# A change to a kernel

A Trainium2 kernel in raw Bass. Each change is traced through the code before it is run; then its result is given, and at the end why.

## The inputs

From the reference program:

~~~python
kernel_name = 'mk_gnn_preln_d4_gnn_r32_641c8f'
~~~

The reference program's inputs, by name, type and shape:

~~~text
x: float32 [3125, 96]
src: int32 [100000]
dst: int32 [100000]
edge_attr_32: float32 [100000, 32]
edge_attr_96: float32 [100000, 96]
edge_weight: float32 [100000]
L0_gnn_W: float32 [96, 96]
L0_gnn_bias: float32 [96]
L0_gnn_gamma: float32 [96]
L0_gnn_beta: float32 [96]
L1_gnn_W0: float32 [96, 96]
L1_gnn_b0: float32 [96]
L1_gnn_g0: float32 [96]
L1_gnn_be0: float32 [96]
L1_gnn_W1: float32 [96, 96]
L1_gnn_b1: float32 [96]
L1_gnn_g1: float32 [96]
L1_gnn_be1: float32 [96]
L2_gnn_mW1: float32 [128, 96]
L2_gnn_mb1: float32 [96]
L2_gnn_mW2: float32 [96, 96]
L2_gnn_mb2: float32 [96]
L2_gnn_gW1: float32 [128, 96]
L2_gnn_gb1: float32 [96]
L2_gnn_gW2: float32 [96, 1]
L2_gnn_gb2: float32 [1]
L2_gnn_uW1: float32 [192, 96]
L2_gnn_ub1: float32 [96]
L2_gnn_uW2: float32 [96, 96]
L2_gnn_ub2: float32 [96]
L2_gnn_ln_g: float32 [96]
L2_gnn_ln_b: float32 [96]
L3_gnn_W_pre: float32 [96, 96]
L3_gnn_b_pre: float32 [96]
L3_gnn_W1: float32 [96, 96]
L3_gnn_b1: float32 [96]
L3_gnn_W2: float32 [96, 96]
L3_gnn_b2: float32 [96]
~~~

## The kernel

This version passes the check below. Parts that the changes do not touch are left out, as marked.

~~~python
from contextlib import ExitStack, contextmanager
import concourse.bass as bass
from concourse import mybir
F32 = mybir.dt.float32
F16 = mybir.dt.float16
BF16 = mybir.dt.bfloat16
I32 = mybir.dt.int32
ALU = mybir.AluOpType
ACT = mybir.ActivationFunctionType
AX = mybir.AxisListType
P = 128
J = 8
GROUP = P * J
WIN = 40
BANK = 512
EPS = 1e-5
PER_BANK = 5
TURNS = 4
CHUNK = 500
SCATTER_BANK = 4
PARTS = 3
def node_split(n_nodes):
# ... lines 23 to 26 left out
def program(nc, D, out):
    N, F = D["x"].shape
    PN, C = node_split(N)
    G = D["src"].shape[0]
    PAIRS = G // 2
    F1 = F + 1
    ROUNDS = -(-N // WIN)
    assert C % PER_BANK == 0 and C <= 7 * TURNS and N + WIN <= 8 * BANK and F == 96
    BANKS = C // PER_BANK
    TBANKS = -(-C // TURNS)
    CB = -(-C // 3)
    BLOCK_BANKS = [(c, min(CB, C - c)) for c in range(0, C, CB)]
    BLOCK = C * WIN
    assert CB * WIN <= BANK and BLOCK <= 2048
    STEP = max(k for k in range(1, BANK // WIN + 1) if PAIRS % k == 0)
    STEPS = G // STEP
    assert STEPS % 2 == 0
    CHUNKS = [(k, min(CHUNK, N - k)) for k in range(0, N, CHUNK)]
    table = nc.dram_tensor("table", (N, F), F32, kind="Internal").ap()
    blocks = nc.dram_tensor("blocks", (G, PN, BLOCK), F16, kind="Internal").ap()
    table2 = nc.dram_tensor("table2", (N, 2 * F), F32, kind="Internal").ap()
    ctx = ExitStack()
    with ctx:
        def sb(name, shape, dt=F32):
            return ctx.enter_context(nc.sbuf_tensor(name, shape, dt))
        x = sb("x", [PN, C, F])
        h = sb("h", [PN, C, F])
        t = sb("t", [PN, C, F])
        sq = sb("sq", [PN, C, F])
        store = sb("store", [P, C * 2 * F])
        pre = store[0:PN, :].rearrange("p (c f) -> p c f", c=C)
        hot_cd = store[:, 0:J * BLOCK // 2].bitcast(F16).rearrange("p (j m) -> p j m", j=J)
        parts = store[0:PN, 0:PARTS * C * F // 2].bitcast(BF16).rearrange("p (k c f) -> p k c f", k=PARTS, c=C)
        stat = sb("stat", [PN, C])
        var = sb("var", [PN, C])
        std = sb("std", [PN, C])
        rstd = sb("rstd", [PN, C])
        deg = sb("deg", [PN, C])
        dis = sb("dis", [PN, C])
        featT = sb("featT", [F1, N])
        aggT = sb("aggT", [F1, N + WIN])
        hidT = sb("hidT", [F1, N])
# ... lines 69 to 96 left out
        ident = sb("ident", [P, P])
# ... lines 98 to 105 left out
        def vector_rows(name, parts=PN):
            tile_, src_ = row_consts(name, D[name].shape[0], parts)
            loads.append((tile_[:], src_))
            return tile_
        def vector_column(name):
            n = D[name].shape[0]
            tile_ = sb("col_" + name, [n, 1])
            loads.append((tile_[:], D[name].rearrange("(f a) -> f a", a=1)))
            return tile_
        def matrix(name, *parts):
            width = sum(D[w].shape[1] for w, _ in parts)
            with_bias = any(b for _, b in parts)
            tile_ = sb(name, [F1 if with_bias else F, width])
            at = 0
            for w, b in parts:
                n = D[w].shape[1]
                loads.append((tile_[0:F, at:at + n], D[w][0:F, :]))
                if b:
                    loads.append((tile_[F:F1, at:at + n], D[b].rearrange("(a f) -> a f", a=1)))
                at += n
            return tile_
        L0_bias, L0_gamma, L0_beta = (vector_rows("L0_gnn_" + k) for k in ("bias", "gamma", "beta"))
        L1_b = [vector_rows(f"L1_gnn_b{k}") for k in range(2)]
        L1_g = [vector_rows(f"L1_gnn_g{k}") for k in range(2)]
        L1_be = [vector_rows(f"L1_gnn_be{k}") for k in range(2)]
        L2_ub2, L2_g, L2_b = (vector_rows("L2_gnn_" + k) for k in ("ub2", "ln_g", "ln_b"))
        L2_ub1 = vector_column("L2_gnn_ub1")
        L3_b1 = vector_column("L3_gnn_b1")
        W0 = sb("W0", [F1, F1])
# ... lines 135 to 139 left out
        W2u_a = sb("W2u_a", [F, F])
        loads.append((W2u_x[:], D["L2_gnn_uW1"][0:F, :]))
        loads.append((W2u_a[:], D["L2_gnn_uW1"][F:2 * F, :]))
        W2u2 = matrix("W2u2", ("L2_gnn_uW2", None))
        W3pre = matrix("W3pre", ("L3_gnn_W_pre", "L3_gnn_b_pre"))
        W3a = matrix("W3a", ("L3_gnn_W1", None))
        W3b = matrix("W3b", ("L3_gnn_W2", "L3_gnn_b2"))
        ED = D["L2_gnn_mW1"].shape[0] - F
        Q = P // ED
# ... lines 149 to 158 left out
        ps = ctx.enter_context(nc.psum_tensor("ps", [P, 8, BANK], F32))
        def by_tile(T, rows_):
            return T[0:rows_, 0:N].rearrange("f (p c) -> f c p", c=C)
        def banks(width):
            return ps[0:PN, 0:BANKS, 0:PER_BANK * width].rearrange("p b (k m) -> p b k m", m=width)
        def in_banks(T):
            return T.rearrange("p (b k) m -> p b k m", k=PER_BANK)
        def bank_rows(T):
            return T[:].unsqueeze(1).unsqueeze(1).to_broadcast([PN, BANKS, PER_BANK, F])
        def node_rows(T):
            return T[:].unsqueeze(1).to_broadcast([PN, C, F])
        def per_node(T, width=F):
            return T[:].unsqueeze(2).to_broadcast([PN, C, width])
        @contextmanager
        def signals(*names):
            with ExitStack() as s:
                sems = [s.enter_context(nc.semaphore(n)) for n in names]
                yield sems
                for one in sems:
                    nc.sync.sem_clear(one)
                nc.all_engine_barrier(sem_only=True)
        def linker(engine, sem):
            count = [0]
            def link(ins):
                count[0] += 1
                ins.then_inc(sem, 1)
                engine.wait_ge(sem, count[0])
            return link
        def center_scale(dve, link, src, dst, var_ready, std_ready, k):
            link(nc.vector.tensor_reduce(stat[:], src[:], AX.X, ALU.add))
            link(nc.vector.tensor_scalar(stat[:], stat[:], -1.0 / F, None, ALU.mult))
            link(nc.vector.tensor_tensor(dst[:], src[:], per_node(stat), ALU.add))
            link(nc.vector.tensor_tensor(sq[:], dst[:], dst[:], ALU.mult))
            link(nc.vector.tensor_reduce(var[:], sq[:], AX.X, ALU.add))
            nc.vector.tensor_scalar(var[:], var[:], 1.0 / F, EPS, ALU.mult, ALU.add).then_inc(var_ready, 1)
            dve.wait_ge(std_ready, k + 1)
            link(nc.vector.reciprocal(rstd[:], std[:]))
            link(nc.vector.tensor_tensor(dst[:], dst[:], per_node(rstd), ALU.mult))
        def root(act, var_ready, std_ready, k):
            act.wait_ge(var_ready, k + 1)
            nc.scalar.activation(std[:], var[:], ACT.Sqrt).then_inc(std_ready, 1)
        def project(pe, T, rows_, W, width, done):
            tiles = by_tile(T, rows_)
            for c in range(C):
                at = (c % PER_BANK) * width
                mm = pe.matmul(ps[0:PN, c // PER_BANK, at:at + width], tiles[:, c, :], W[0:rows_, 0:width],
                               start=True, stop=True)
            mm.then_inc(done, 1)
        def turn(pe, T, done):
            for c in range(C):
                at = (c % TURNS) * PN
                mm = pe.transpose(ps[0:F, c // TURNS, at:at + PN], T[:, c, :], ident[0:PN, 0:PN])
                if c % TURNS == TURNS - 1 or c == C - 1:
                    mm.then_inc(done, 1)
        def turned(k):
            n = min(TURNS, C - TURNS * k)
            return ps[0:F, k, 0:n * PN].rearrange("f (k p) -> f k p", p=PN)
        def turned_home(T, k):
            return by_tile(T, F)[:, TURNS * k:min(C, TURNS * (k + 1)), :]
        def first_window():
            nc.vector.tensor_copy(iota_r[:], iota[:])
            nc.vector.tensor_copy(base_r[:], base_f[0:1, :])
            nc.vector.tensor_copy(base_i[:], base_f[0:1, :])
        with signals("s_x", "s_dst", "s_loads", "s_zero", "s_const", "s_steps", "s_var", "s_std", "s_h", "s_w0",
                     "s_dstf", "s_base", "s_rel", "s_bad", "s_spread", "s_fine", "s_hgb", "s_src") as S:
            (x_in, dst_in, loaded, zeroed, consts, steps, var_ready, std_ready, h_ready, w0_zero,
             dstf_ready, base_ready, rel_done, bad_ready, spread_ready, stored, hgb, src_in) = S
            with nc.Block() as block:
                @block.sync
                def _(sp):
                    sp.dma_start(x[:], D["x"].rearrange("(p c) f -> p c f", c=C)).then_inc(x_in, 16)
                    sp.dma_start(dst_i[:], D["dst"]).then_inc(dst_in, 16)
                    sp.dma_start(src_i[:], D["src_cols"]).then_inc(src_in, 16)
                    sp.dma_start(wgt[:], D["edge_weight"]).then_inc(loaded, 16)
                    sp.wait_ge(w0_zero, 1)
                    for to, fro in loads:
                        with nc.allow_non_contiguous_dma(reason="columns of biases"):
                            sp.dma_start(to, fro).then_inc(loaded, 16)
                    sp.wait_ge(h_ready, 1)
                    sp.dma_start(table.rearrange("(p c) f -> p c f", c=C), h[:]).then_inc(stored, 16)
                    sp.wait_ge(stored, 16)
                    sp.wait_ge(loaded, 16 * (len(loads) + 1))
                @block.gpsimd
                def _(pool):
                    link = linker(pool, zeroed)
                    link(nc.gpsimd.memset(W0[:], 0.0))
                    nc.gpsimd.memset(W0[F:F1, F:F1], 1.0).then_inc(w0_zero, 1)
                    pool.wait_ge(w0_zero, 1)
                    link(nc.gpsimd.memset(ident[:], 0.0))
                    link(nc.gpsimd.affine_select(out=ident[:], in_=ident[:], compare_op=ALU.not_equal, fill=1.0,
# ... lines 249 to 264 left out
                def _(pe):
                    pe.wait_ge(consts, 1)
                    pe.wait_ge(dstf_ready, 1)
                    pe.matmul(ps[:, 0, 0:G], ones[0:1, :],
                              dst_f[0:1, :].rearrange("p (g j) -> p g j", j=J)[:, :, 0],
                              start=True, stop=True).then_inc(base_ready, 1)
                    pe.wait_ge(bad_ready, 1)
                    pe.matmul(ps[:, 1, 0:1], ones[:], bad_sum[:], start=True, stop=True).then_inc(spread_ready, 1)
                @block.scalar
                def _(act):
                    root(act, var_ready, std_ready, 0)
                @block.vector
                def _(dve):
                    link = linker(dve, steps)
                    dve.wait_ge(x_in, 16)
                    center_scale(dve, link, x, h, var_ready, std_ready, 0)
                    nc.vector.tensor_scalar(h[:], h[:], 0.0, None, ALU.max).then_inc(h_ready, 1)
                    dve.wait_ge(dst_in, 16)
                    nc.vector.tensor_copy(dst_f[:], dst_i[:]).then_inc(dstf_ready, 1)
                    dve.wait_ge(base_ready, 1)
                    dve.wait_ge(dstf_ready, 1)
                    link(nc.vector.tensor_copy(base_f[:], ps[:, 0, 0:G]))
                    grouped = rel[:].rearrange("p (g j) -> p g j", j=J)
# ... lines 288 to 292 left out
                    link(nc.vector.scalar_tensor_tensor(out=bad[:], in0=dst_f[:], scalar=0.0, in1=bad[:],
                                                        op0=ALU.is_ge, op1=ALU.mult))
                    nc.vector.tensor_reduce(bad_sum[:], bad[:], AX.X, ALU.add).then_inc(bad_ready, 1)
                    dve.wait_ge(spread_ready, 1)
                    link(nc.vector.tensor_scalar(fine[:], ps[:, 1, 0:1], 0.5, None, ALU.is_lt))
# ... lines 298 to 347 left out
                    def _(sp):
                        with sp.Fori(0, PAIRS) as i:
                            for b in range(2):
                                sp.wait_ge((scattered if layer in ("L0", "L1") else rows_used)[b], free(i))
                                sp.dma_start(idx[b][:], D["src"][bass.ds(2 * i + b, 1)].rearrange(
                                    "a p j -> (a p) j")).then_inc(idx_in[b], 16)
                                if layer == "L2":
                                    sp.wait_ge(mlp_ready[b], free(i))
                                    sp.dma_start(attr[b][:, 0:GROUP * ED // P], D["edge_attr_32"][
                                        bass.ds(2 * i + b, 1)].rearrange("a p m -> (a p) m")).then_inc(attr_in[b], 16)
                                if layer == "L3":
                                    sp.wait_ge(rows_used[b], free(i))
                                    sp.dma_start(attr[b][:], D["edge_attr_96"][
                                        bass.ds(2 * i + b, 1)].rearrange("a p m -> (a p) m")).then_inc(attr_in[b], 16)
# ... lines 362 to 576 left out
        def block_pass():
            names = ["blocks_in", "multiplied"]
            with signals(*[f"s_{n}{b}" for n in names for b in range(2)], "s_summed") as S:
                blocks_in, multiplied, summed = S[0:2], S[2:4], S[4]
                with nc.Block() as block:
                    @block.sync
                    def _(sp):
                        with sp.Fori(0, STEPS // 2) as i:
                            for b in range(2):
                                sp.wait_ge(multiplied[b], i + 1)
                                sp.dma_start(step_blocks[b][:], blocks[bass.ds((2 * i + b) * STEP, STEP)].rearrange(
                                    "g p m -> p g m")).then_inc(blocks_in[b], 16)
# ... lines 589 to 606 left out
                    def _(dve):
                        dve.sem_inc(summed, 2 * STEP)
                        with dve.Fori(0, STEPS // 2) as i:
                            for b in range(2):
                                dve.wait_ge(multiplied[b], i + 2)
                                for k in range(STEP):
                                    g = (2 * i + b) * STEP + k
                                    first = dve.value_load(base_i[0:1, bass.ds(g, 1)], min_val=0, max_val=N)
                                    home = aggT[0:F, bass.ds(first, WIN)]
                                    nc.vector.tensor_tensor(home, ps[0:F, SCATTER_BANK + b, k * WIN:(k + 1) * WIN],
                                                            home, ALU.add).then_inc(summed, 1)
                                    dve.wait_ge(summed, g + 2 * STEP + 1)
        def l1_edges():
            with nc.If(rounds < 2):
                block_pass()
            with nc.Else():
                edge_pass("L1")
        def split_table(link):
            link(nc.vector.tensor_copy(parts[:, 0], h[:]))
            link(nc.vector.tensor_tensor(t[:], h[:], parts[:, 0], ALU.subtract))
            link(nc.vector.tensor_copy(parts[:, 1], t[:]))
            link(nc.vector.tensor_tensor(t[:], t[:], parts[:, 1], ALU.subtract))
            link(nc.vector.tensor_copy(parts[:, 2], t[:]))
        def finish_layer_norm(dve, link, gamma, beta):
            link(nc.vector.tensor_tensor(t[:], t[:], node_rows(gamma), ALU.mult))
            link(nc.vector.tensor_tensor(t[:], t[:], node_rows(beta), ALU.add))
        edge_pass("L0")
        with signals("s_proj", "s_steps", "s_var", "s_std", "s_h", "s_turned", "s_deg", "s_sdeg", "s_stored") as S:
            projected, steps, var_ready, std_ready, h_ready, turn_done, deg_ready, sdeg, stored = S
            with nc.Block() as block:
                @block.tensor
                def _(pe):
                    project(pe, aggT, F1, W0, F1, projected)
                    pe.wait_ge(h_ready, 1)
                    turn(pe, h, turn_done)
                @block.scalar
                def _(act):
                    act.wait_ge(deg_ready, 1)
                    nc.scalar.activation(std[:], deg[:], ACT.Sqrt).then_inc(sdeg, 1)
                    root(act, var_ready, std_ready, 0)
                    root(act, var_ready, std_ready, 1)
                @block.vector
                def _(dve):
                    link = linker(dve, steps)
                    dve.wait_ge(projected, 1)
                    nc.vector.tensor_scalar(deg[:].rearrange("p (b k) -> p b k", k=PER_BANK), banks(F1)[:, :, :, F],
                                            1.0, None, ALU.add).then_inc(deg_ready, 1)
                    dve.wait_ge(sdeg, 1)
                    link(nc.vector.reciprocal(dis[:], std[:]))
                    link(nc.vector.tensor_tensor(in_banks(t[:]), banks(F1)[:, :, :, 0:F], bank_rows(L0_bias), ALU.add))
                    center_scale(dve, link, t, t, var_ready, std_ready, 0)
                    finish_layer_norm(dve, link, L0_gamma, L0_beta)
                    link(nc.vector.tensor_tensor(x[:], x[:], t[:], ALU.add))
                    center_scale(dve, link, x, h, var_ready, std_ready, 1)
                    link(nc.vector.tensor_scalar(h[:], h[:], 0.0, None, ALU.max))
                    nc.vector.tensor_tensor(h[:], h[:], per_node(dis), ALU.mult).then_inc(h_ready, 1)
                    dve.wait_ge(h_ready, 1)
                    for k in range(TBANKS):
                        dve.wait_ge(turn_done, k + 1)
                        nc.vector.tensor_copy(turned_home(aggT, k), turned(k))
                    split_table(link)
                    first_window()
                @block.sync
                def _(sp):
                    sp.wait_ge(h_ready, 1)
                    sp.dma_start(table.rearrange("(p c) f -> p c f", c=C), h[:]).then_inc(stored, 16)
                    sp.wait_ge(stored, 16)
        l1_edges()
        def l1_tail(dve, link, k, projected, var_ready, std_ready, z_ready, tanh_done):
            dve.wait_ge(projected, 1)
            nc_dis = dis[:].rearrange("p (b k) -> p b k", k=PER_BANK).unsqueeze(3).to_broadcast(
                [PN, BANKS, PER_BANK, F])
            link(nc.vector.tensor_tensor(in_banks(t[:]), banks(F), nc_dis, ALU.mult))
            nc.vector.tensor_tensor(t[:], t[:], node_rows(L1_b[k]), ALU.add).then_inc(z_ready, 1)
            dve.wait_ge(tanh_done, 1)
            center_scale(dve, link, h, t, var_ready, std_ready, 0)
            finish_layer_norm(dve, link, L1_g[k], L1_be[k])
        with signals("s_proj", "s_steps", "s_var", "s_std", "s_h", "s_turned", "s_z", "s_tanh", "s_stored") as S:
            projected, steps, var_ready, std_ready, h_ready, turn_done, z_ready, tanh_done, stored = S
            with nc.Block() as block:
                @block.tensor
                def _(pe):
                    project(pe, aggT, F, W1[0], F, projected)
                    pe.wait_ge(h_ready, 1)
                    turn(pe, h, turn_done)
                @block.scalar
                def _(act):
                    act.wait_ge(z_ready, 1)
                    nc.scalar.activation(h[:], t[:], ACT.Tanh).then_inc(tanh_done, 1)
                    root(act, var_ready, std_ready, 0)
                @block.vector
                def _(dve):
                    link = linker(dve, steps)
                    l1_tail(dve, link, 0, projected, var_ready, std_ready, z_ready, tanh_done)
                    nc.vector.tensor_tensor(h[:], t[:], per_node(dis), ALU.mult).then_inc(h_ready, 1)
                    dve.wait_ge(h_ready, 1)
                    for k in range(TBANKS):
                        dve.wait_ge(turn_done, k + 1)
                        nc.vector.tensor_copy(turned_home(aggT, k), turned(k))
                    split_table(link)
                    first_window()
                @block.sync
                def _(sp):
                    sp.wait_ge(h_ready, 1)
                    sp.dma_start(table.rearrange("(p c) f -> p c f", c=C), h[:]).then_inc(stored, 16)
                    sp.wait_ge(stored, 16)
        l1_edges()
        PRE_TILES = 8
        PRE_STEPS = [(k, min(PRE_TILES, C - k)) for k in range(0, C, PRE_TILES)]
        with signals("s_proj", "s_steps", "s_var", "s_std", "s_h", "s_turned", "s_z", "s_tanh", "s_feat", "s_pre",
                     "s_pret", "s_stored") as S:
            (projected, steps, var_ready, std_ready, h_ready, turn_done, z_ready, tanh_done, feat_ready, pre_done,
             pre_taken, stored) = S
            with nc.Block() as block:
                @block.tensor
                def _(pe):
                    project(pe, aggT, F, W1[1], F, projected)
                    pe.wait_ge(h_ready, 1)
                    turn(pe, h, turn_done)
                    pe.wait_ge(feat_ready, TBANKS)
                    tiles = by_tile(featT, F1)
                    for s, (c0, n) in enumerate(PRE_STEPS):
                        if s >= 2:
                            pe.wait_ge(pre_taken, s - 1)
                        for c in range(c0, c0 + n):
                            k = c - c0
                            mm = pe.matmul(ps[0:PN, 4 * (s % 2) + k // 2, (k % 2) * 2 * F:(k % 2 + 1) * 2 * F],
                                           tiles[:, c, :], W2in[:], start=True, stop=True)
                        mm.then_inc(pre_done, 1)
                @block.scalar
                def _(act):
                    act.wait_ge(z_ready, 1)
                    nc.scalar.activation(h[:], t[:], ACT.Tanh).then_inc(tanh_done, 1)
                    root(act, var_ready, std_ready, 0)
                    root(act, var_ready, std_ready, 1)
                @block.vector
                def _(dve):
                    link = linker(dve, steps)
                    l1_tail(dve, link, 1, projected, var_ready, std_ready, z_ready, tanh_done)
                    link(nc.vector.tensor_tensor(x[:], x[:], t[:], ALU.add))
                    center_scale(dve, link, x, h, var_ready, std_ready, 1)
                    nc.vector.tensor_scalar(h[:], h[:], 0.0, None, ALU.max).then_inc(h_ready, 1)
                    for k in range(TBANKS):
                        dve.wait_ge(turn_done, k + 1)
                        nc.vector.tensor_copy(turned_home(featT, k), turned(k)).then_inc(feat_ready, 1)
                    first_window()
                    nc.vector.memset(aggT[:], 0.0)
                    for s, (c0, n) in enumerate(PRE_STEPS):
                        dve.wait_ge(pre_done, s + 1)
                        for k in range(0, n, 2):
                            m = min(2, n - k)
                            last = nc.vector.tensor_copy(
                                pre[:, c0 + k:c0 + k + m, :],
                                ps[0:PN, 4 * (s % 2) + k // 2, 0:m * 2 * F].rearrange("p (k f) -> p k f", k=m))
                        last.then_inc(pre_taken, 1)
                @block.sync
                def _(sp):
                    sp.wait_ge(pre_taken, len(PRE_STEPS))
                    sp.dma_start(table2.rearrange("(p c) f -> p c f", c=C), pre[:]).then_inc(stored, 16)
                    sp.wait_ge(stored, 16)
        edge_pass("L2")
        with signals("s_agg", "s_aggt", "s_hid", "s_hidt", "s_proj", "s_steps", "s_var", "s_std", "s_h", "s_turned",
                     "s_feat", "s_pre", "s_tab", "s_stored") as S:
            (agg_done, agg_taken, hid_done, hid_taken, projected, steps, var_ready, std_ready, h_ready, turn_done,
             feat_ready, pre_done, table_ready, stored) = S
            with nc.Block() as block:
                @block.tensor
                def _(pe):
                    for n, (at, w) in enumerate(CHUNKS):
                        pe.matmul(ps[0:F, n, 0:w], W2msg[:], aggT[0:F1, at:at + w], start=True,
                                  stop=True).then_inc(agg_done, 1)
                    for n, (at, w) in enumerate(CHUNKS):
                        pe.wait_ge(agg_taken, n + 1)
                        pe.matmul(ps[0:F, n, 0:w], W2u_x[:], featT[0:F, at:at + w], start=True, stop=False)
                        pe.matmul(ps[0:F, n, 0:w], W2u_a[:], aggT[0:F, at:at + w], start=False,
                                  stop=True).then_inc(hid_done, 1)
                    pe.wait_ge(hid_taken, len(CHUNKS))
                    project(pe, hidT, F, W2u2, F, projected)
                    pe.wait_ge(h_ready, 1)
                    turn(pe, h, turn_done)
                    pe.wait_ge(feat_ready, TBANKS)
                    project(pe, featT, F1, W3pre, F, pre_done)
                @block.scalar
                def _(act):
                    for n, (at, w) in enumerate(CHUNKS):
                        act.wait_ge(hid_done, n + 1)
                        nc.scalar.activation(hidT[0:F, at:at + w], ps[0:F, n, 0:w], ACT.Gelu,
                                             bias=L2_ub1[:, 0:1]).then_inc(hid_taken, 1)
                    root(act, var_ready, std_ready, 0)
                    root(act, var_ready, std_ready, 1)
                    act.wait_ge(pre_done, 1)
                    nc.scalar.activation(in_banks(t[:]), banks(F), ACT.Gelu).then_inc(table_ready, 1)
                @block.vector
                def _(dve):
                    link = linker(dve, steps)
                    for n, (at, w) in enumerate(CHUNKS):
                        dve.wait_ge(agg_done, n + 1)
                        nc.vector.tensor_copy(aggT[0:F, at:at + w], ps[0:F, n, 0:w]).then_inc(agg_taken, 1)
                    dve.wait_ge(projected, 1)
                    link(nc.vector.tensor_tensor(in_banks(t[:]), banks(F), bank_rows(L2_ub2), ALU.add))
                    link(nc.vector.tensor_tensor(t[:], t[:], h[:], ALU.add))
                    center_scale(dve, link, t, t, var_ready, std_ready, 0)
                    finish_layer_norm(dve, link, L2_g, L2_b)
                    link(nc.vector.tensor_tensor(x[:], x[:], t[:], ALU.add))
                    center_scale(dve, link, x, h, var_ready, std_ready, 1)
                    nc.vector.tensor_scalar(h[:], h[:], 0.0, None, ALU.max).then_inc(h_ready, 1)
                    for k in range(TBANKS):
                        dve.wait_ge(turn_done, k + 1)
                        nc.vector.tensor_copy(turned_home(featT, k), turned(k)).then_inc(feat_ready, 1)
                    first_window()
                    nc.vector.memset(aggT[:], 0.0)
                @block.sync
                def _(sp):
                    sp.wait_ge(table_ready, 1)
                    sp.dma_start(table.rearrange("(p c) f -> p c f", c=C), t[:]).then_inc(stored, 16)
                    sp.wait_ge(stored, 16)
        edge_pass("L3")
        with signals("s_sum", "s_hid", "s_hidt", "s_proj", "s_xt", "s_y", "s_xd", "s_steps", "s_out", "s_stored") as S:
# ... lines 825 to 827 left out
                def _(pe):
                    for n, (at, w) in enumerate(CHUNKS):
                        pe.wait_ge(sum_ready, n + 1)
                        pe.matmul(ps[0:F, n, 0:w], W3a[:], aggT[0:F, at:at + w], start=True,
                                  stop=True).then_inc(hid_done, 1)
                    pe.wait_ge(hid_taken, len(CHUNKS))
                    project(pe, hidT, F1, W3b, F, projected)
                    pe.wait_ge(y_ready, 1)
                    project(pe, aggT, F, ident, F, x_turned)
                @block.scalar
                def _(act):
                    for n, (at, w) in enumerate(CHUNKS):
                        act.wait_ge(hid_done, n + 1)
                        nc.scalar.activation(hidT[0:F, at:at + w], ps[0:F, n, 0:w], ACT.Gelu,
                                             bias=L3_b1[:, 0:1]).then_inc(hid_taken, 1)
                    act.wait_ge(projected, 1)
                    nc.scalar.activation(in_banks(t[:]), banks(F), ACT.Gelu).then_inc(y_ready, 1)
                @block.vector
                def _(dve):
                    link = linker(dve, steps)
                    for n, (at, w) in enumerate(CHUNKS):
                        nc.vector.tensor_tensor(aggT[0:F, at:at + w], featT[0:F, at:at + w], aggT[0:F, at:at + w],
                                                ALU.add).then_inc(sum_ready, 1)
                    dve.wait_ge(y_ready, 1)
                    link(nc.vector.tensor_tensor(x[:], x[:], t[:], ALU.add))
                    dve.wait_ge(x_turned, 1)
                    nc.vector.tensor_tensor(in_banks(x[:]), banks(F), in_banks(x[:]), ALU.add).then_inc(out_ready, 1)
                @block.sync
                def _(sp):
                    sp.wait_ge(out_ready, 1)
                    sp.dma_start(out.rearrange("(p c) f -> p c f", c=C), x[:]).then_inc(stored, 16)
                    sp.wait_ge(stored, 16)
def kernel(**inputs):
# ... lines 861 to 882 left out
    for name, a in arrays.items():
        a = _np.ascontiguousarray(a)
        feeds[f"in_{name}"] = a
        D[name] = nc.dram_tensor(f"in_{name}", a.shape, _mybir.dt.from_np(a.dtype), kind="ExternalInput").ap()
    out = nc.dram_tensor("out_x", inputs["x"].shape, F32, kind="ExternalOutput").ap()
# ... lines 888 to 891 left out
~~~

## The check

Each version is built for the chip and then run in the instruction-level simulator with its race detector on. The run must end, and the outputs must be finite and agree with the reference within bounds. A version can fail by a data race, a semaphore race, a deadlock, NaN or inf, wrong values, a read of memory that it has not written, or a refusal by the build. The simulator fills memory that was never written with NaN and refuses most reads of bytes that still belong to an earlier tile. The race detector takes semaphore waits and drains, with what follows from them, as order. Queue order serves between TensorE's matmuls and transposes, except in the row-tile case below; on another engine it does not order a compute instruction's write after an earlier compute instruction's read, whatever the distance. It also counts as data races, when nothing orders them, two engines on one PSUM bank and 32-partition quadrant, reads included; two matmuls from different row tiles of one tiling mode into one bank and quadrant; and two Pool instructions in which different Q7 cores both read or both write the same 16 partitions, the cores being counted from each operand's start partition. A wait on an engine's compute instruction covers its earlier compute instructions. Most reads of SBUF or PSUM bytes last written under another tensor's name are refused, padding included.

## Change 1, to the kernel above

~~~diff
--- before.py
+++ after.py
@@ -52,12 +52,16 @@
         x = sb("x", [PN, C, F])
         h = sb("h", [PN, C, F])
         t = sb("t", [PN, C, F])
-        sq = sb("sq", [PN, C, F])
+        x_beta = sb("x_beta", [PN, C, F])
         store = sb("store", [P, C * 2 * F])
         pre = store[0:PN, :].rearrange("p (c f) -> p c f", c=C)
         hot_cd = store[:, 0:J * BLOCK // 2].bitcast(F16).rearrange("p (j m) -> p j m", j=J)
         parts = store[0:PN, 0:PARTS * C * F // 2].bitcast(BF16).rearrange("p (k c f) -> p k c f", k=PARTS, c=C)
-        stat = sb("stat", [PN, C])
+        halves = sb("halves", [PN, C, 6])
+        neg_mean = sb("neg_mean", [PN, C])
+        apart = sb("apart", [PN, C])
+        scale = sb("scale", [PN, C])
+        shift = sb("shift", [PN, C])
         var = sb("var", [PN, C])
         std = sb("std", [PN, C])
         rstd = sb("rstd", [PN, C])
@@ -128,7 +132,7 @@
         L1_b = [vector_rows(f"L1_gnn_b{k}") for k in range(2)]
         L1_g = [vector_rows(f"L1_gnn_g{k}") for k in range(2)]
         L1_be = [vector_rows(f"L1_gnn_be{k}") for k in range(2)]
-        L2_ub2, L2_g, L2_b = (vector_rows("L2_gnn_" + k) for k in ("ub2", "ln_g", "ln_b"))
+        L2_g, L2_b = (vector_rows("L2_gnn_" + k) for k in ("ln_g", "ln_b"))
         L2_ub1 = vector_column("L2_gnn_ub1")
         L3_b1 = vector_column("L3_gnn_b1")
         W0 = sb("W0", [F1, F1])
@@ -140,7 +144,7 @@
         W2u_a = sb("W2u_a", [F, F])
         loads.append((W2u_x[:], D["L2_gnn_uW1"][0:F, :]))
         loads.append((W2u_a[:], D["L2_gnn_uW1"][F:2 * F, :]))
-        W2u2 = matrix("W2u2", ("L2_gnn_uW2", None))
+        W2u2 = matrix("W2u2", ("L2_gnn_uW2", "L2_gnn_ub2"))
         W3pre = matrix("W3pre", ("L3_gnn_W_pre", "L3_gnn_b_pre"))
         W3a = matrix("W3a", ("L3_gnn_W1", None))
         W3b = matrix("W3b", ("L3_gnn_W2", "L3_gnn_b2"))
@@ -184,16 +188,45 @@
                 ins.then_inc(sem, 1)
                 engine.wait_ge(sem, count[0])
             return link
-        def center_scale(dve, link, src, dst, var_ready, std_ready, k):
-            link(nc.vector.tensor_reduce(stat[:], src[:], AX.X, ALU.add))
-            link(nc.vector.tensor_scalar(stat[:], stat[:], -1.0 / F, None, ALU.mult))
-            link(nc.vector.tensor_tensor(dst[:], src[:], per_node(stat), ALU.add))
-            link(nc.vector.tensor_tensor(sq[:], dst[:], dst[:], ALU.mult))
-            link(nc.vector.tensor_reduce(var[:], sq[:], AX.X, ALU.add))
-            nc.vector.tensor_scalar(var[:], var[:], 1.0 / F, EPS, ALU.mult, ALU.add).then_inc(var_ready, 1)
+        def statistics(dve, link, src, var_ready, std_ready, k):
+            for c in range(C):
+                last = nc.vector.bn_stats(halves[:, c, :], src(c))
+            link(last)
+            link(nc.vector.tensor_tensor(apart[:], halves[:, :, 1], halves[:, :, 4], ALU.subtract))
+            nc.vector.tensor_tensor(var[:], halves[:, :, 2], halves[:, :, 5], ALU.add)
+            link(nc.vector.scalar_tensor_tensor(out=apart[:], in0=apart[:], scalar=0.25, in1=apart[:],
+                                                op0=ALU.mult, op1=ALU.mult))
+            link(nc.vector.tensor_scalar(apart[:], apart[:], EPS, None, ALU.add))
+            nc.vector.scalar_tensor_tensor(out=var[:], in0=var[:], scalar=1.0 / F, in1=apart[:],
+                                           op0=ALU.mult, op1=ALU.add).then_inc(var_ready, 1)
+            link(nc.vector.tensor_tensor(neg_mean[:], halves[:, :, 1], halves[:, :, 4], ALU.add))
+            link(nc.vector.tensor_scalar(neg_mean[:], neg_mean[:], -0.5, None, ALU.mult))
             dve.wait_ge(std_ready, k + 1)
             link(nc.vector.reciprocal(rstd[:], std[:]))
-            link(nc.vector.tensor_tensor(dst[:], dst[:], per_node(rstd), ALU.mult))
+        def normalize(link, src, dst):
+            for c in range(C):
+                last = nc.vector.tensor_scalar(dst[:, c, :], src(c), neg_mean[:, c:c + 1], rstd[:, c:c + 1],
+                                               ALU.add, ALU.mult)
+            link(last)
+        ACT_TILES = C * 8 // 25
+        def normalize_relu(link, with_dis, scale_ready, done_):
+            if with_dis:
+                link(nc.vector.tensor_tensor(scale[:], rstd[:], dis[:], ALU.mult))
+            else:
+                link(nc.vector.tensor_copy(scale[:], rstd[:]))
+            nc.vector.tensor_tensor(shift[:], neg_mean[:], scale[:], ALU.mult).then_inc(scale_ready, 1)
+            for c in range(C - ACT_TILES):
+                last = nc.vector.tensor_scalar(h[:, c, :], x[:, c, :], neg_mean[:, c:c + 1], 0.0, ALU.add, ALU.max)
+            link(last)
+            for c in range(C - ACT_TILES):
+                last = nc.vector.tensor_scalar(h[:, c, :], h[:, c, :], scale[:, c:c + 1], None, ALU.mult)
+            last.then_inc(done_, 1)
+        def normalize_relu_act(act, scale_ready, done_):
+            act.wait_ge(scale_ready, 1)
+            for c in range(C - ACT_TILES, C):
+                last = nc.scalar.activation(h[:, c, :], x[:, c, :], ACT.Relu, bias=shift[:, c:c + 1],
+                                            scale=scale[:, c:c + 1])
+            last.then_inc(done_, 1)
         def root(act, var_ready, std_ready, k):
             act.wait_ge(var_ready, k + 1)
             nc.scalar.activation(std[:], var[:], ACT.Sqrt).then_inc(std_ready, 1)
@@ -220,9 +253,9 @@
             nc.vector.tensor_copy(base_r[:], base_f[0:1, :])
             nc.vector.tensor_copy(base_i[:], base_f[0:1, :])
         with signals("s_x", "s_dst", "s_loads", "s_zero", "s_const", "s_steps", "s_var", "s_std", "s_h", "s_w0",
-                     "s_dstf", "s_base", "s_rel", "s_bad", "s_spread", "s_fine", "s_hgb", "s_src") as S:
+                     "s_dstf", "s_base", "s_rel", "s_bad", "s_spread", "s_fine", "s_hgb", "s_src", "s_scale") as S:
             (x_in, dst_in, loaded, zeroed, consts, steps, var_ready, std_ready, h_ready, w0_zero,
-             dstf_ready, base_ready, rel_done, bad_ready, spread_ready, stored, hgb, src_in) = S
+             dstf_ready, base_ready, rel_done, bad_ready, spread_ready, stored, hgb, src_in, scale_ready) = S
             with nc.Block() as block:
                 @block.sync
                 def _(sp):
@@ -234,7 +267,7 @@
                     for to, fro in loads:
                         with nc.allow_non_contiguous_dma(reason="columns of biases"):
                             sp.dma_start(to, fro).then_inc(loaded, 16)
-                    sp.wait_ge(h_ready, 1)
+                    sp.wait_ge(h_ready, 2)
                     sp.dma_start(table.rearrange("(p c) f -> p c f", c=C), h[:]).then_inc(stored, 16)
                     sp.wait_ge(stored, 16)
                     sp.wait_ge(loaded, 16 * (len(loads) + 1))
@@ -273,12 +306,13 @@
                 @block.scalar
                 def _(act):
                     root(act, var_ready, std_ready, 0)
+                    normalize_relu_act(act, scale_ready, h_ready)
                 @block.vector
                 def _(dve):
                     link = linker(dve, steps)
                     dve.wait_ge(x_in, 16)
-                    center_scale(dve, link, x, h, var_ready, std_ready, 0)
-                    nc.vector.tensor_scalar(h[:], h[:], 0.0, None, ALU.max).then_inc(h_ready, 1)
+                    statistics(dve, link, lambda c: x[:, c, :], var_ready, std_ready, 0)
+                    normalize_relu(link, False, scale_ready, h_ready)
                     dve.wait_ge(dst_in, 16)
                     nc.vector.tensor_copy(dst_f[:], dst_i[:]).then_inc(dstf_ready, 1)
                     dve.wait_ge(base_ready, 1)
@@ -627,17 +661,24 @@
             link(nc.vector.tensor_copy(parts[:, 1], t[:]))
             link(nc.vector.tensor_tensor(t[:], t[:], parts[:, 1], ALU.subtract))
             link(nc.vector.tensor_copy(parts[:, 2], t[:]))
-        def finish_layer_norm(dve, link, gamma, beta):
-            link(nc.vector.tensor_tensor(t[:], t[:], node_rows(gamma), ALU.mult))
-            link(nc.vector.tensor_tensor(t[:], t[:], node_rows(beta), ALU.add))
+        def add_beta(beta, done_):
+            nc.gpsimd.tensor_tensor(x_beta[:], x[:], node_rows(beta), ALU.add).then_inc(done_, 1)
+        def take_turned(act, T, turn_done, done_=None):
+            for k in range(TBANKS):
+                act.wait_ge(turn_done, k + 1)
+                copied = nc.scalar.copy(turned_home(T, k), turned(k))
+                if done_ is not None:
+                    copied.then_inc(done_, 1)
         edge_pass("L0")
-        with signals("s_proj", "s_steps", "s_var", "s_std", "s_h", "s_turned", "s_deg", "s_sdeg", "s_stored") as S:
-            projected, steps, var_ready, std_ready, h_ready, turn_done, deg_ready, sdeg, stored = S
+        with signals("s_proj", "s_steps", "s_var", "s_std", "s_h", "s_turned", "s_deg", "s_sdeg",
+                     "s_beta", "s_scale", "s_stored") as S:
+            (projected, steps, var_ready, std_ready, h_ready, turn_done, deg_ready, sdeg, beta_ready, scale_ready,
+             stored) = S
             with nc.Block() as block:
                 @block.tensor
                 def _(pe):
                     project(pe, aggT, F1, W0, F1, projected)
-                    pe.wait_ge(h_ready, 1)
+                    pe.wait_ge(h_ready, 2)
                     turn(pe, h, turn_done)
                 @block.scalar
                 def _(act):
@@ -645,6 +686,11 @@
                     nc.scalar.activation(std[:], deg[:], ACT.Sqrt).then_inc(sdeg, 1)
                     root(act, var_ready, std_ready, 0)
                     root(act, var_ready, std_ready, 1)
+                    normalize_relu_act(act, scale_ready, h_ready)
+                    take_turned(act, aggT, turn_done)
+                @block.gpsimd
+                def _(pool):
+                    add_beta(L0_beta, beta_ready)
                 @block.vector
                 def _(dve):
                     link = linker(dve, steps)
@@ -654,21 +700,19 @@
                     dve.wait_ge(sdeg, 1)
                     link(nc.vector.reciprocal(dis[:], std[:]))
                     link(nc.vector.tensor_tensor(in_banks(t[:]), banks(F1)[:, :, :, 0:F], bank_rows(L0_bias), ALU.add))
-                    center_scale(dve, link, t, t, var_ready, std_ready, 0)
-                    finish_layer_norm(dve, link, L0_gamma, L0_beta)
-                    link(nc.vector.tensor_tensor(x[:], x[:], t[:], ALU.add))
-                    center_scale(dve, link, x, h, var_ready, std_ready, 1)
-                    link(nc.vector.tensor_scalar(h[:], h[:], 0.0, None, ALU.max))
-                    nc.vector.tensor_tensor(h[:], h[:], per_node(dis), ALU.mult).then_inc(h_ready, 1)
-                    dve.wait_ge(h_ready, 1)
-                    for k in range(TBANKS):
-                        dve.wait_ge(turn_done, k + 1)
-                        nc.vector.tensor_copy(turned_home(aggT, k), turned(k))
+                    statistics(dve, link, lambda c: t[:, c, :], var_ready, std_ready, 0)
+                    normalize(link, lambda c: t[:, c, :], t)
+                    link(nc.vector.tensor_tensor(t[:], t[:], node_rows(L0_gamma), ALU.mult))
+                    dve.wait_ge(beta_ready, 1)
+                    link(nc.vector.tensor_tensor(x[:], x_beta[:], t[:], ALU.add))
+                    statistics(dve, link, lambda c: x[:, c, :], var_ready, std_ready, 1)
+                    normalize_relu(link, True, scale_ready, h_ready)
+                    dve.wait_ge(h_ready, 2)
                     split_table(link)
                     first_window()
                 @block.sync
                 def _(sp):
-                    sp.wait_ge(h_ready, 1)
+                    sp.wait_ge(h_ready, 2)
                     sp.dma_start(table.rearrange("(p c) f -> p c f", c=C), h[:]).then_inc(stored, 16)
                     sp.wait_ge(stored, 16)
         l1_edges()
@@ -679,8 +723,9 @@
             link(nc.vector.tensor_tensor(in_banks(t[:]), banks(F), nc_dis, ALU.mult))
             nc.vector.tensor_tensor(t[:], t[:], node_rows(L1_b[k]), ALU.add).then_inc(z_ready, 1)
             dve.wait_ge(tanh_done, 1)
-            center_scale(dve, link, h, t, var_ready, std_ready, 0)
-            finish_layer_norm(dve, link, L1_g[k], L1_be[k])
+            statistics(dve, link, lambda c: h[:, c, :], var_ready, std_ready, 0)
+            normalize(link, lambda c: h[:, c, :], t)
+            link(nc.vector.tensor_tensor(t[:], t[:], node_rows(L1_g[k]), ALU.mult))
         with signals("s_proj", "s_steps", "s_var", "s_std", "s_h", "s_turned", "s_z", "s_tanh", "s_stored") as S:
             projected, steps, var_ready, std_ready, h_ready, turn_done, z_ready, tanh_done, stored = S
             with nc.Block() as block:
@@ -694,15 +739,14 @@
                     act.wait_ge(z_ready, 1)
                     nc.scalar.activation(h[:], t[:], ACT.Tanh).then_inc(tanh_done, 1)
                     root(act, var_ready, std_ready, 0)
+                    take_turned(act, aggT, turn_done)
                 @block.vector
                 def _(dve):
                     link = linker(dve, steps)
                     l1_tail(dve, link, 0, projected, var_ready, std_ready, z_ready, tanh_done)
+                    link(nc.vector.tensor_tensor(t[:], t[:], node_rows(L1_be[0]), ALU.add))
                     nc.vector.tensor_tensor(h[:], t[:], per_node(dis), ALU.mult).then_inc(h_ready, 1)
                     dve.wait_ge(h_ready, 1)
-                    for k in range(TBANKS):
-                        dve.wait_ge(turn_done, k + 1)
-                        nc.vector.tensor_copy(turned_home(aggT, k), turned(k))
                     split_table(link)
                     first_window()
                 @block.sync
@@ -713,21 +757,33 @@
         l1_edges()
         PRE_TILES = 8
         PRE_STEPS = [(k, min(PRE_TILES, C - k)) for k in range(0, C, PRE_TILES)]
+        def take_products(engine, copy, pre_done, pre_taken, odd):
+            for s, (c0, n) in enumerate(PRE_STEPS):
+                engine.wait_ge(pre_done, s + 1)
+                pairs = [(k, min(2, n - k)) for k in range(0, n, 2)][odd::2]
+                for k, m in pairs:
+                    last = copy(pre[:, c0 + k:c0 + k + m, :],
+                                ps[0:PN, 4 * (s % 2) + k // 2, 0:m * 2 * F].rearrange("p (k f) -> p k f", k=m))
+                if pairs:
+                    last.then_inc(pre_taken, 1)
+                else:
+                    engine.sem_inc(pre_taken, 1)
         with signals("s_proj", "s_steps", "s_var", "s_std", "s_h", "s_turned", "s_z", "s_tanh", "s_feat", "s_pre",
-                     "s_pret", "s_stored") as S:
+                     "s_even", "s_odd", "s_beta", "s_scale", "s_stored") as S:
             (projected, steps, var_ready, std_ready, h_ready, turn_done, z_ready, tanh_done, feat_ready, pre_done,
-             pre_taken, stored) = S
+             even_taken, odd_taken, beta_ready, scale_ready, stored) = S
             with nc.Block() as block:
                 @block.tensor
                 def _(pe):
                     project(pe, aggT, F, W1[1], F, projected)
-                    pe.wait_ge(h_ready, 1)
+                    pe.wait_ge(h_ready, 2)
                     turn(pe, h, turn_done)
                     pe.wait_ge(feat_ready, TBANKS)
                     tiles = by_tile(featT, F1)
                     for s, (c0, n) in enumerate(PRE_STEPS):
                         if s >= 2:
-                            pe.wait_ge(pre_taken, s - 1)
+                            pe.wait_ge(even_taken, s - 1)
+                            pe.wait_ge(odd_taken, s - 1)
                         for c in range(c0, c0 + n):
                             k = c - c0
                             mm = pe.matmul(ps[0:PN, 4 * (s % 2) + k // 2, (k % 2) * 2 * F:(k % 2 + 1) * 2 * F],
@@ -739,36 +795,35 @@
                     nc.scalar.activation(h[:], t[:], ACT.Tanh).then_inc(tanh_done, 1)
                     root(act, var_ready, std_ready, 0)
                     root(act, var_ready, std_ready, 1)
+                    normalize_relu_act(act, scale_ready, h_ready)
+                    take_turned(act, featT, turn_done, feat_ready)
+                    take_products(act, nc.scalar.copy, pre_done, odd_taken, 1)
+                @block.gpsimd
+                def _(pool):
+                    add_beta(L1_be[1], beta_ready)
+                    pool.wait_ge(projected, 1)
+                    nc.gpsimd.memset(aggT[:], 0.0)
                 @block.vector
                 def _(dve):
                     link = linker(dve, steps)
                     l1_tail(dve, link, 1, projected, var_ready, std_ready, z_ready, tanh_done)
-                    link(nc.vector.tensor_tensor(x[:], x[:], t[:], ALU.add))
-                    center_scale(dve, link, x, h, var_ready, std_ready, 1)
-                    nc.vector.tensor_scalar(h[:], h[:], 0.0, None, ALU.max).then_inc(h_ready, 1)
-                    for k in range(TBANKS):
-                        dve.wait_ge(turn_done, k + 1)
-                        nc.vector.tensor_copy(turned_home(featT, k), turned(k)).then_inc(feat_ready, 1)
+                    dve.wait_ge(beta_ready, 1)
+                    link(nc.vector.tensor_tensor(x[:], x_beta[:], t[:], ALU.add))
+                    statistics(dve, link, lambda c: x[:, c, :], var_ready, std_ready, 1)
+                    normalize_relu(link, False, scale_ready, h_ready)
                     first_window()
-                    nc.vector.memset(aggT[:], 0.0)
-                    for s, (c0, n) in enumerate(PRE_STEPS):
-                        dve.wait_ge(pre_done, s + 1)
-                        for k in range(0, n, 2):
-                            m = min(2, n - k)
-                            last = nc.vector.tensor_copy(
-                                pre[:, c0 + k:c0 + k + m, :],
-                                ps[0:PN, 4 * (s % 2) + k // 2, 0:m * 2 * F].rearrange("p (k f) -> p k f", k=m))
-                        last.then_inc(pre_taken, 1)
+                    take_products(dve, nc.vector.tensor_copy, pre_done, even_taken, 0)
                 @block.sync
                 def _(sp):
-                    sp.wait_ge(pre_taken, len(PRE_STEPS))
+                    sp.wait_ge(even_taken, len(PRE_STEPS))
+                    sp.wait_ge(odd_taken, len(PRE_STEPS))
                     sp.dma_start(table2.rearrange("(p c) f -> p c f", c=C), pre[:]).then_inc(stored, 16)
                     sp.wait_ge(stored, 16)
         edge_pass("L2")
         with signals("s_agg", "s_aggt", "s_hid", "s_hidt", "s_proj", "s_steps", "s_var", "s_std", "s_h", "s_turned",
-                     "s_feat", "s_pre", "s_tab", "s_stored") as S:
+                     "s_feat", "s_pre", "s_tab", "s_beta", "s_scale", "s_stored") as S:
             (agg_done, agg_taken, hid_done, hid_taken, projected, steps, var_ready, std_ready, h_ready, turn_done,
-             feat_ready, pre_done, table_ready, stored) = S
+             feat_ready, pre_done, table_ready, beta_ready, scale_ready, stored) = S
             with nc.Block() as block:
                 @block.tensor
                 def _(pe):
@@ -781,8 +836,14 @@
                         pe.matmul(ps[0:F, n, 0:w], W2u_a[:], aggT[0:F, at:at + w], start=False,
                                   stop=True).then_inc(hid_done, 1)
                     pe.wait_ge(hid_taken, len(CHUNKS))
-                    project(pe, hidT, F, W2u2, F, projected)
-                    pe.wait_ge(h_ready, 1)
+                    hid_tiles, feat_tiles = by_tile(hidT, F1), by_tile(featT, F)
+                    for c in range(C):
+                        at = (c % PER_BANK) * F
+                        home = ps[0:PN, c // PER_BANK, at:at + F]
+                        pe.matmul(home, hid_tiles[:, c, :], W2u2[:], start=True, stop=False)
+                        mm = pe.matmul(home, feat_tiles[:, c, :], ident[0:F, 0:F], start=False, stop=True)
+                    mm.then_inc(projected, 1)
+                    pe.wait_ge(h_ready, 2)
                     turn(pe, h, turn_done)
                     pe.wait_ge(feat_ready, TBANKS)
                     project(pe, featT, F1, W3pre, F, pre_done)
@@ -794,6 +855,8 @@
                                              bias=L2_ub1[:, 0:1]).then_inc(hid_taken, 1)
                     root(act, var_ready, std_ready, 0)
                     root(act, var_ready, std_ready, 1)
+                    normalize_relu_act(act, scale_ready, h_ready)
+                    take_turned(act, featT, turn_done, feat_ready)
                     act.wait_ge(pre_done, 1)
                     nc.scalar.activation(in_banks(t[:]), banks(F), ACT.Gelu).then_inc(table_ready, 1)
                 @block.vector
@@ -803,18 +866,21 @@
                         dve.wait_ge(agg_done, n + 1)
                         nc.vector.tensor_copy(aggT[0:F, at:at + w], ps[0:F, n, 0:w]).then_inc(agg_taken, 1)
                     dve.wait_ge(projected, 1)
-                    link(nc.vector.tensor_tensor(in_banks(t[:]), banks(F), bank_rows(L2_ub2), ALU.add))
-                    link(nc.vector.tensor_tensor(t[:], t[:], h[:], ALU.add))
-                    center_scale(dve, link, t, t, var_ready, std_ready, 0)
-                    finish_layer_norm(dve, link, L2_g, L2_b)
-                    link(nc.vector.tensor_tensor(x[:], x[:], t[:], ALU.add))
-                    center_scale(dve, link, x, h, var_ready, std_ready, 1)
-                    nc.vector.tensor_scalar(h[:], h[:], 0.0, None, ALU.max).then_inc(h_ready, 1)
-                    for k in range(TBANKS):
-                        dve.wait_ge(turn_done, k + 1)
-                        nc.vector.tensor_copy(turned_home(featT, k), turned(k)).then_inc(feat_ready, 1)
+                    def update(c):
+                        return ps[0:PN, c // PER_BANK, c % PER_BANK * F:(c % PER_BANK + 1) * F]
+                    statistics(dve, link, update, var_ready, std_ready, 0)
+                    normalize(link, update, t)
+                    link(nc.vector.tensor_tensor(t[:], t[:], node_rows(L2_g), ALU.mult))
+                    dve.wait_ge(beta_ready, 1)
+                    link(nc.vector.tensor_tensor(x[:], x_beta[:], t[:], ALU.add))
+                    statistics(dve, link, lambda c: x[:, c, :], var_ready, std_ready, 1)
+                    normalize_relu(link, False, scale_ready, h_ready)
                     first_window()
-                    nc.vector.memset(aggT[:], 0.0)
+                @block.gpsimd
+                def _(pool):
+                    add_beta(L2_b, beta_ready)
+                    pool.wait_ge(hid_done, len(CHUNKS))
+                    nc.gpsimd.memset(aggT[:], 0.0)
                 @block.sync
                 def _(sp):
                     sp.wait_ge(table_ready, 1)
~~~

### Trace

1. The hunks, in order.
 - Buffers: `sq` and `stat` go; `x_beta` [PN,C,F], `halves` [PN,C,6], `neg_mean`, `apart`, `scale`, `shift` [PN,C] come.
 - `L2_ub2` stops being a row constant and becomes row F of `W2u2` [97,96].
 - `center_scale` is replaced by `statistics`, `normalize`, `normalize_relu` (DVE) and `normalize_relu_act` (ACT).
 - Setup: semaphore `s_scale`, `h_ready` now reaches 2.
 - `finish_layer_norm` goes; `add_beta` (Pool) and `take_turned` (ACT) come.
 - L0 section: Pool block, ACT evacuation into `aggT`, `s_beta`, `s_scale`.
 - L1 first section: ACT evacuation into `aggT`.
 - L1 second section: `take_products` split over DVE and ACT (`even_taken`, `odd_taken`), Pool memset of `aggT`.
 - L2 section: bias and residual inside PE, statistics read from PSUM, Pool memset of `aggT`.

2. Names and counts. Setup lists 10+9 = 19 names and unpacks 19. L0 lists 11 and unpacks 11. The second L1 section lists 10+5 and unpacks 15. L2 lists 10+6 and unpacks 16. Every printed caller of `center_scale` and `finish_layer_norm` is replaced. SBUF growth is 600+4*100 bytes less 100 and less 384 for C = 25, about half a KiB; the total cannot be formed.

3. Does `statistics` compute the variance? `halves[:, :, 1]` and `4` serve as the means of two 48-element halves, `2` and `5` as their sums of squared deviations. Then var = (M2a+M2b)/96 + 0.25*(ma-mb)^2 + EPS, the pooled formula for equal halves, and the mean is half the sum. The Trainium skill does not state the layout of the six values; the code is consistent with count, mean, M2 twice. Source and output are fp32, with one tensor input, which is legal from PSUM too.

4. Is `statistics` ordered on DVE? The skill's Vector engine page warns that a same-engine read after write needs a semaphore. `link(last)` covers all C `bn_stats`. `apart` is linked. The `var` sum is unlinked, but the next linked `scalar_tensor_tensor` comes after it and its wait covers it before the second `var` write. `apart + EPS` is linked before that write reads it. `neg_mean` is linked twice, which also covers all reads of `halves`. `rstd` is linked after `std_ready`. On the second call, `var` is rewritten only after `std_ready` 1, so ACT's earlier read is over; `std` is rewritten by root 1 only after `var_ready` 2, which follows the linked reciprocal. Every hazard has a wait.

5. Is `normalize_relu` ordered? `scale` is linked, then `shift` increments `scale_ready`. The first loop writes tiles 0..16 of `h` (C = 25, ACT_TILES = 8) and is linked; the second rewrites them in place and its last increments `h_ready`. ACT waits `scale_ready` and writes tiles 17..24, disjoint. ACT reads `x`, written by DMA or a linked DVE add before `scale_ready`. Do older readers of `h` remain? In the second L1 section those are `bn_stats` and `normalize`, both linked, and ACT's own Tanh, waited through `tanh_done`. In L2, `h` is no longer read for the residual. Since `scale` is positive, max(x-m,0)*scale equals Relu(x*scale+shift).

6. Can `h_ready` pass early? Two engines add 1 each. Setup's SP, L0's PE, SP and DVE, and PE of the second L1 section and L2 all wait for 2, the full total. In the first L1 section DVE alone increments and waits stay at 1. No wait can be met by a wrong subset.

7. Pool `add_beta`: reads `x` and a loaded row constant, writes `x_beta`, all SBUF from partition 0. DVE waits `beta_ready` before `tensor_tensor(x[:], x_beta[:], t[:], ALU.add)`, so both the new bytes and the overwrite of `x` are ordered. The sum x + beta + t*gamma equals the former one. The first L1 section, which does not update `x`, keeps the explicit beta add, linked.

8. Pool memset of `aggT`, second L1 section: after `projected`, whose increment is on the last of 25 matmuls reading `aggT`; nothing later there touches it. L2: after `hid_done` reaches `len(CHUNKS)`. The last increment covers the earlier PE reads, and PE had waited all `agg_taken`, so DVE's writes are before it too. Both Pool instructions start at partition 0, so each 16 partitions belong to one core.

9. `take_turned`: ACT waits `turn_done` k+1 for bank k, while PE goes on to bank k+1; banks differ. In both cases where it writes `aggT`, PE's `project` reads precede the transposes, and a wait on the transpose covers them. Writing `featT` in L2 follows PE's residual reads the same way. PE waits `feat_ready` 7 before reusing banks. In L0, DVE's `split_table` rewrites `t` and reads `h` after `h_ready` 2; nobody else uses `t` then.

10. `take_products`, C = 25: steps (0,8), (8,8), (16,8), (24,1). For s=0 DVE takes banks 0 and 2, ACT 1 and 3, with columns of `pre` disjoint. For s=1 the banks are 4..7. For s=2 PE waits both counts at 1, for s=3 both at 2. In s=3 DVE takes bank 4, and ACT has no pair, so it runs `engine.sem_inc(pre_taken, 1)` from the sequencer. Could this stand in for an unfinished ACT copy? SP waits for 4 of exactly 4 increments, so the three completions are all needed. PE's wait for 2 comes before `pre_done` 4, hence before that `sem_inc`. No substitution is possible.

11. L2 on PE. For each c, `start=True, stop=False` then `start=False, stop=True` into the same 96 columns. The skill's PSUM page says `first_mm` clears bits, not data, across the bank; the groups are opened and closed in sequence, so clearing touches the bits only of finished groups. All 25 follow `hid_taken` of every chunk, so ACT has left the banks, and `agg_taken` was waited earlier.
 The moving `ident[0:F,0:F]` adds `featT` transposed, which holds the same values as the former `h`.

12. Is row F of `hidT` written before L2 reads it with F1 rows? L3 already projects `hidT` with F1, and ACT writes only `hidT[0:F]`. The printed L3 engine code sets no such row, so its writer is earlier in left-out lines, most plausibly among the Pool initialisations. This stays a residual risk. Row F of `W2u2` is loaded under `loaded`, which SP waits in full.

13. `statistics(dve, link, update, ...)` and `normalize(link, update, t)` read PSUM banks 0..4 while ACT runs only `root` from SBUF and PE waits `h_ready` 2. The final `normalize` read is linked before that. No bank is shared, and later `t` is overwritten by Gelu only after `pre_done`.

14. Weighing: no fault follows from the printed lines. The riskiest new access is the F1-row read of `hidT` in L2, supported by L3's same read with no writer printed between; next is ACT and DVE sharing the evacuation, closed by `pe.wait_ge(odd_taken, s - 1)` and its even twin. The forecast is that the version passes, with doubt left for the unseen ones row and the layout of `bn_stats`.

Verdict before the run: it passes the check (chance of passing: 84 in 100).

### Result

The version passed the check.

## Why change 1 passed

A near version failed with a semaphore race:

~~~text
SemaphoreRace: DVE (I-3763) increments semaphore 148:s_pret from 2 to 3 and is not ordered after PE (I-3540)'s wait for it >= 2, which can be met by Activation (I-3583) (incremented it to 2) and also by this update: on hardware the wait may pass after either.
~~~

From that version to this one:

~~~diff
--- before.py
+++ after.py
@@ -770,7 +770,7 @@
                     engine.sem_inc(pre_taken, 1)
         with signals("s_proj", "s_steps", "s_var", "s_std", "s_h", "s_turned", "s_z", "s_tanh", "s_feat", "s_pre",
-                     "s_pret", "s_beta", "s_scale", "s_stored") as S:
+                     "s_even", "s_odd", "s_beta", "s_scale", "s_stored") as S:
             (projected, steps, var_ready, std_ready, h_ready, turn_done, z_ready, tanh_done, feat_ready, pre_done,
-             pre_taken, beta_ready, scale_ready, stored) = S
+             even_taken, odd_taken, beta_ready, scale_ready, stored) = S
             with nc.Block() as block:
                 @block.tensor
@@ -783,5 +783,6 @@
                     for s, (c0, n) in enumerate(PRE_STEPS):
                         if s >= 2:
-                            pe.wait_ge(pre_taken, 2 * (s - 1))
+                            pe.wait_ge(even_taken, s - 1)
+                            pe.wait_ge(odd_taken, s - 1)
                         for c in range(c0, c0 + n):
                             k = c - c0
@@ -797,5 +798,5 @@
                     normalize_relu_act(act, scale_ready, h_ready)
                     take_turned(act, featT, turn_done, feat_ready)
-                    take_products(act, nc.scalar.copy, pre_done, pre_taken, 1)
+                    take_products(act, nc.scalar.copy, pre_done, odd_taken, 1)
                 @block.gpsimd
                 def _(pool):
@@ -812,8 +813,9 @@
                     normalize_relu(link, False, scale_ready, h_ready)
                     first_window()
-                    take_products(dve, nc.vector.tensor_copy, pre_done, pre_taken, 0)
+                    take_products(dve, nc.vector.tensor_copy, pre_done, even_taken, 0)
                 @block.sync
                 def _(sp):
-                    sp.wait_ge(pre_taken, 2 * len(PRE_STEPS))
+                    sp.wait_ge(even_taken, len(PRE_STEPS))
+                    sp.wait_ge(odd_taken, len(PRE_STEPS))
                     sp.dma_start(table2.rearrange("(p c) f -> p c f", c=C), pre[:]).then_inc(stored, 16)
                     sp.wait_ge(stored, 16)
~~~

The riskiest place is the product evacuation in the second L1 section. Two engines report to PE, and `if s >= 2:` lets it reuse the four banks of step s-2.

In the near version both increment `s_pret` and PE waits `2 * (s - 1)`. At s = 2 that is 2, meant as DVE's and ACT's first increments. DVE may already be at step 1, since PE issues steps 0 and 1 without that wait, so two DVE increments could also give 2. PE could then write banks 1 and 3 before ACT had copied them. The message reports the ambiguous wait, not the overwrite: Activation I-3583 made it 2, DVE I-3763 takes it from 2 to 3, and PE I-3540's wait may pass after either. That these are ACT's step 0 and DVE's step 1 is likely; the message gives no steps.

`pe.wait_ge(even_taken, s - 1)` and `pe.wait_ge(odd_taken, s - 1)` give each counter one incrementing engine. A count of 1 then means that engine's step 0, whichever other engine runs ahead. SP's two waits for `len(PRE_STEPS)` follow suit. For these increments of 1, the rule is that an increment which a wait did not count must be ordered after the wait or after the increments that it counted; the message reports one that is not ordered after the wait. The early overwrite was not run on a chip.

The trace in hindsight. The forecast was right. Step 10 decided it: it followed both counts (1 at s = 2, 2 at s = 3, 4 of 4 for SP) and tested substitution, though only for the sequencer's `sem_inc`; the danger of one shared counter, which the near version shows, was not stated. One detail is false: step 5 lists ACT's Tanh among the readers of `h`, while `nc.scalar.activation(h[:], t[:], ACT.Tanh)` reads `t` and writes `h`; the wait on `tanh_done` orders that write all the same. C = 25 is an inference, since `node_split` is left out; the figures 17, 8, 7 and 4 rest on it. Step 3 guessed the six-value layout of `bn_stats`, and step 12 guessed the writer of row F of `hidT`. The pass bears out in the simulator that the layout serves and that row F is written before it is read: values agreed and no unwritten read was refused. Which instruction writes that row stays unseen. The chip was not run.

To carry over. When one consumer's evacuation is split over two engines, check whether a wait on a shared semaphore could be met by two increments of the faster engine; a counter per engine, each waited for, removes that reading.
